# A change to a kernel

A Trainium2 kernel in raw Bass. Each change is traced through the code before it is run; then its result is given, and at the end why.

## The inputs

The reference program's inputs, by name, type and shape:

~~~text
x: float32 [8192, 128]
adj: int32 [8192, 8192]
L1_gnn_W: float32 [128, 128]
L1_gnn_a: float32 [256, 1]
L2_gnn_W: float32 [128, 128]
L2_gnn_a: float32 [256, 1]
L3_gnn_W: float32 [128, 128]
L3_gnn_a: float32 [256]
~~~

## The kernel

This version passes the check below. Parts that the changes do not touch are left out, as marked.

~~~python
from contextlib import ExitStack
import concourse.bass as bass
from concourse import mybir
F32 = mybir.dt.float32
BF16 = mybir.dt.bfloat16
FP8 = mybir.dt.float8e4
I32 = mybir.dt.int32
U32 = mybir.dt.uint32
U8 = mybir.dt.uint8
U16 = mybir.dt.uint16
ALU = mybir.AluOpType
ACT = mybir.ActivationFunctionType
AXX = mybir.AxisListType.X
P = 128
N = 8192
F = 128
T = N // P
WORD = 16
WPG = P // WORD
COLS = 2 * WPG
NW = N // WORD
EXPONENT = 0x7F800000
TOP_BIT = 2.0 ** WORD
MORE = 8
DEEP = 4
SLOTS = 24
SIZES = (12, 3, 2, 2, 5)
GROUPS = len(SIZES)
FIRST = [sum(SIZES[:g]) for g in range(GROUPS)]
SURE = 2
HALF = SLOTS // 2
LATER = 2
SRT = (SLOTS + 7) // 8 * 8
CI = 512
NC = N // CI
TC = CI // P
STORE_AT = (0, 1, 3, 5)
STORES = TC * len(STORE_AT)
TRB = 8
PIECES = 4
PW = N // PIECES
HT = PW // P // TRB
COUNT_AT = {2: (0, 1), 3: (2,), 4: (3,), 5: (4,), 6: (5,), 7: (6, 7)}
BIG = 3.0e38
LOWEST_AT = 8
XQ = 4
SPLIT_BEHIND = {1: (0,), 2: (1, 2), 3: (3,)}
EPS = 1e-5
THR = 1e-4
TINY = 1e-30
QJ = T // 4
SPREAD_AT = 51
THETA_AT = 56
RATIO_AT = 8
CHAIN = 2
LN_EXP = "natural_log_exp_and_others"
STEPS_SET = "sigmoid_and_others"
WR = 8
BATCH = 8
AR = BATCH + 2
AHEAD_AT = 1
LAG = BATCH + 2
STEEP = 2.0 ** 30
EXPO_AT = 50
XW_AT = 36
NORM = 8
BEHIND = 4
WARM = 4
WARM_UP = 20
GXP = 8
WEIGHED_FIRST = 3
OWN_FIRST = tuple(range(1, T, 2))
OWN_AT = {12: 8, 24: 24, 34: 40, 46: 56}
OWN = tuple(OWN_AT.values())
def hold(eng, sem, value):
    eng.wait_ge(sem, value)
    if not isinstance(value, int):
        eng.sem_inc(SPARE[0], 1)
SPARE = []
SEMS = []
def own_tiles(c):
    return OWN_FIRST if isinstance(c, int) and c == 0 else OWN
def act_tiles_before(c, j):
    here = sum(i not in own_tiles(c) for i in range(j))
    return here if isinstance(c, int) and c == 0 else c * (T - len(OWN)) + (here + len(OWN) - len(OWN_FIRST))
def own_tiles_before(c, j):
    here = sum(i in own_tiles(c) for i in range(j))
    return here if isinstance(c, int) and c == 0 else c * len(OWN) + (here + len(OWN_FIRST) - len(OWN))
def lift_bank(c, j):
    return sum(i not in own_tiles(c) for i in range(j)) % 2
class Phase:
    def __init__(self, nc):
        self.nc, self.all = nc, []
    def __enter__(self):
        SEMS[:] = [self.take]
        return self
    def take(self, name):
        self.all.append(self.nc.alloc_semaphore(name=name))
        return self.all[-1]
    def __exit__(self, *_):
        self.nc.all_engine_barrier()
        self.nc.clear_and_free_semaphores(self.all)
        self.nc.all_engine_barrier()
class Steps:
    def __init__(self, eng, sem, base=0):
        self.eng, self.sem, self.base, self.n = eng, sem, base, 0
    def did(self, ins):
        self.n += 1
        ins.then_inc(self.sem, 1)
    def settle(self):
        if self.base + self.n > 0:
            self.eng.wait_ge(self.sem, self.base + self.n)
    def do(self, ins):
        self.did(ins)
        self.settle()
class Count:
    def __init__(self, eng, sem, start=0):
        self.eng, self.sem, self.at, self.n = eng, sem, start, 0
    def wait(self, n=1):
        self.at += n
        if self.at > 0:
            self.eng.wait_ge(self.sem, self.at)
    def did(self, ins):
        self.n += 1
        ins.then_inc(self.sem, 1)
    def settle(self):
        n, self.n = self.n, 0
        self.wait(n)
    def do(self, ins):
        self.did(ins)
        self.settle()
class Tally:
    def __init__(self, eng, sem, start=0):
        self.eng, self.sem, self.n = eng, sem, 0
        self.reg = eng.alloc_register(f"tally_{sem.name}")
        eng.reg_mov(self.reg, start)
    def wait(self, n=1):
        self.eng.reg_add(self.reg, self.reg, n)
        hold(self.eng, self.sem, self.reg)
    def did(self, ins):
        self.n += 1
        ins.then_inc(self.sem, 1)
    def settle(self):
        n, self.n = self.n, 0
        self.wait(n)
    def do(self, ins):
        self.did(ins)
        self.settle()
def neighbour_max(nc, x, adj, mask_t, x_ext, nm, deg, consts, constants):
    ident_b, ident, powers, code_no, firsts, row_no, sel, found, due, stats = consts
    nohas = found
    with ExitStack() as ctx:
        sb = lambda n, s, d: ctx.enter_context(nc.sbuf_tensor(n, s, d))
        sem = SEMS[0]
        adjb = sb("adjb", [P, PIECES, PW], I32)
        stage = sb("stage", [P, 2, T, CI], FP8)
        lone = sb("lone", [P, 2, 2, CI], FP8)
        top = sb("top", [P, 2, CI], F32)
        merged = sb("merged", [P, CI], F32)
        ring = sb("ring", [P, SLOTS, F], F32)
        xs = sb("xs", [P, 3, T, F], BF16)
        codes = sb("codes", [P, NW], F32)
        opens = sb("opens", [P, T, WPG], F32)
        top_bit = sb("top_bit", [P, 1], F32)
        keys = sb("keys", [P, NW + (DEEP - 1) * MORE], F32)
        many = sb("many", [P, MORE], F32)
        many_no = sb("many_no", [P, MORE], I32)
        many_high = sb("many_high", [P, DEEP - 1, MORE], F32)
        srt = sb("srt", [P, SRT], F32)
        bit = stats[:, 0:SRT, 1].bitcast(I32)
        base = sb("base", [P, SRT], I32)
        pad = sb("pad", [P, SRT], F32)
        junk = stats[:, :, 0]
        idx = sb("idx", [P, 2, SRT], U32)
        need = sb("need", [P, 2, 4], BF16)
        need_i = sb("need_i", [1, 2, 4], I32)
        missed = sb("missed", [P, 1], F32)
        missed_all = sb("missed_all", [P, 1], F32)
        flag = sb("flag", [P, 1], I32)
        ones = sb("ones", [P, 1], BF16)
        tp = [ctx.enter_context(nc.psum_tensor(f"tp{i}", [P, TRB, P], BF16)) for i in range(2)]
        tally = ctx.enter_context(nc.psum_tensor("tally", [P, T, COLS], F32))
        first_ps = ctx.enter_context(nc.psum_tensor("first_ps", [P, 2, CI], F32))
        sums = ctx.enter_context(nc.psum_tensor("sums", [P, 2, CI], F32))
        cnt, code_ps, before = tally[:, :, COLS - 1], tally[:, :, 0:WPG], tally[:, :, WPG:COLS - 1]
        spare_sums = tally[:, :, :].rearrange("p t c -> p (t c)")[:, 0:2 * CI].rearrange("p (a n) -> p a n", a=2)
        sums_of = lambda n, lasts: spare_sums if lasts and n > TC * 2 and n % 2 else sums[:, :, :]
        turned_ps = tp[1][:, :, :].rearrange("p a b -> p (a b)").bitcast(F32)
        need_ps = tp[1][0:1, 0, 0:8].bitcast(F32)
        high = keys[:, 0:NW]
        low_half = adjb[:, :, :].bitcast(BF16).rearrange("p h (n two) -> p h n two", two=2)[:, :, :, 0]
        constants_on_pool, constants_on_vector, again = constants(merged)
        x_in = [sem(f"x_in{k}") for k in range(XQ)]
        sel_made = sem("sel_made")
        x_copied = sem("x_copied")
        x_back = sem("x_back")
        rows_step = sem("rows_step")
        x_added = sem("x_added")
        split = sem("split")
        low_ready = sem("low_ready")
        low_in = sem("low_in")
        adj_in = [sem(f"adj_in{h}") for h in range(PIECES)]
        transposed = sem("transposed")
        evacuated = sem("evacuated")
        stage_out = [sem("stage_out0"), sem("stage_out1")]
        counted = sem("counted")
        opens_made = sem("opens_made")
        opens_free = sem("opens_free")
        cnt_used = sem("cnt_used")
        first_made = sem("first_made")
        lone_made = sem("lone_made")
        need_made = sem("need_made")
        need_summed = sem("need_summed")
        need_in = sem("need_in")
        sums_ready = sem("sums_ready")
        sums_used = sem("sums_used")
        top_turned = sem("top_turned")
        top_merged = sem("top_merged")
        top_used = sem("top_used")
        dve_step = sem("dve_step")
        side_step = sem("side_step")
        ring_step = sem("ring_step")
        idx_ready = sem("idx_ready")
        upper_free = sem("upper_free")
        lower_free = sem("lower_free")
        rest_free = sem("rest_free")
        gathered = sem("gathered")
        blanked = sem("blanked")
        rest_ready = sem("rest_ready")
        missed_ready = sem("missed_ready")
        missed_shared = sem("missed_shared")
        flag_ready = sem("flag_ready")
        fb_adj = sem("fb_adj")
        fb_adj_used = sem("fb_adj_used")
        fb_x = sem("fb_x")
        fb_step = sem("fb_step")
        nm_done = sem("nm_done")
        block = ctx.enter_context(nc.Block())
        lim = xs[:, :, :, :].rearrange("p k t f -> p (k t f)").bitcast(F32)[:, 0:N]
        FJ = 32
        xb = stage[:, 0, :, :].rearrange("p a b -> p (a b)").bitcast(F32)[:, 0:FJ * F]
        fb_rows = stage[:, 1, :, :].rearrange("p a b -> p (a b)").bitcast(I32)
        tmp = stage[:, 0, :, :].rearrange("p a b -> p (a b)").bitcast(F32)[:, FJ * F:2 * FJ * F]
        x_again = adjb[:, :, :].rearrange("p h n -> p (h n)").bitcast(F32).rearrange("p (t f) -> p t f", f=F)
        lowest = codes[:, 0:T]
        bn = keys[:, 0:6 * T].rearrange("p (t s) -> p t s", s=6)
        @block.sync
        def _(sp):
            for h in range(PIECES):
                sp.dma_start(adjb[:, h, :], adj[0:P, h * PW:(h + 1) * PW]).then_inc(adj_in[h], 16)
            def rows(t):
                for h in range(PIECES):
                    hold(sp, transposed, (t - 1) * 8 + (h + 1) * HT)
                    sp.dma_start(adjb[:, h, :], adj[bass.ds(t * P, P), h * PW:(h + 1) * PW]).then_inc(adj_in[h], 16)
            for t in range(1, TC):
                for k in SPLIT_BEHIND[t]:
                    quarter = slice(k * T // XQ, (k + 1) * T // XQ)
                    sp.dma_start(nm[:, quarter, :], x.rearrange("(t p) f -> p t f", p=P)[:, quarter, :]).then_inc(x_in[k], 16)
                rows(t)
            with sp.Fori(TC, T) as t:
                rows(t)
            sp.wait_ge(transposed, T * 8)
            sp.dma_start(x_again, x.rearrange("(t p) f -> p t f", p=P)).then_inc(x_back, 16)
            sp.wait_ge(flag_ready, 1)
            more = sp.value_load(flag[0:1, 0:1], min_val=0, max_val=1)
            with sp.If(more != 0):
                with sp.Fori(0, T) as t:
                    hold(sp, fb_adj_used, t + 1)
                    sp.dma_start(fb_rows, adj[bass.ds(t * P, P), :]).then_inc(fb_adj, 16)
                    with sp.Fori(0, N // FJ) as s:
                        hold(sp, fb_step, (t * (N // FJ) + s) * 3 + 1)
                        sp.dma_start(
                            xb, x[bass.ds(s * FJ, FJ), :].rearrange("j f -> (j f)").partition_broadcast(P),
                        ).then_inc(fb_x, 16)
        @block.gpsimd
        def _(pool):
            constants_on_pool(pool)
            pool.wait_ge(adj_in[PIECES - 1], 16)
            pool.dma_start(x_ext[P:P + N, :], x).then_inc(x_copied, 16)
            pool.wait_ge(low_ready, 1)
            pool.dma_start(x_ext[0:P, :], top[:, 0, 0:F]).then_inc(low_in, 16)
            sel_steps = Steps(pool, sel_made)
            sel_steps.do(nc.gpsimd.memset(sel[:, :, :], 0.0))
            for k in range(3):
                rows = range(3 * k, (3, 6, 7)[k])
                for at in range(0, P, 32):
                    for r in rows:
                        sel_steps.do(nc.gpsimd.affine_select(out=sel[:, k, :], in_=sel[:, k, :], compare_op=ALU.not_equal, fill=1.0, base=-(at + r), pattern=[[0, 1]], channel_multiplier=1))
            pool.wait_ge(x_copied, 16)
            pool.wait_ge(low_in, 16)
            blanks = Tally(pool, blanked, 1)
            extra = Tally(pool, low_in, 16)
            pool.sem_inc(blanked, 1)
            for free in (upper_free, lower_free, rest_free):
                pool.sem_inc(free, 1)
            def gather(k, first, number, done):
                for s in range(first, first + number):
                    pool.indirect_dma_start(ring[:, s, :], None, x_ext,
                                            bass.IndirectOffsetOnAxis(ap=idx[:, k, s:s + 1], axis=0)).then_inc(done, 16)
            def report():
                extra.wait(0)
                blanks.wait(0)
                pool.sem_inc(rest_ready, 1)
            def tile(t, k, paced=True):
                def follow(part):
                    if paced:
                        hold(pool, transposed, t * 8 + LATER * 8 + part)
                hold(pool, idx_ready, t + 1)
                hold(pool, upper_free, t + 1)
                for part in range(2):
                    follow(part)
                    gather(k, HALF // 2 + 3 * part, 3, gathered)
                report()
                hold(pool, lower_free, t + 1)
                for part in range(3):
                    follow(2 + part)
                    gather(k, 2 * part, 2, gathered)
                hold(pool, rest_free, t + 1)
                gather(k, FIRST[1], SIZES[1], low_in)
                pool.reg_add(extra.reg, extra.reg, 16 * SIZES[1])
                hold(pool, need_in, t + 1)
                for g in range(SURE, GROUPS):
                    rows = pool.value_load(need_i[0:1, k, g - SURE:g - SURE + 1], min_val=0, max_val=P)
                    with pool.If(rows != 0):
                        gather(k, FIRST[g], SIZES[g], low_in)
                        pool.reg_add(extra.reg, extra.reg, 16 * SIZES[g])
                    with pool.If(rows == 0):
                        nc.gpsimd.memset(ring[:, FIRST[g]:FIRST[g] + SIZES[g], :], -BIG).then_inc(blanked, 1)
                        pool.reg_add(blanks.reg, blanks.reg, 1)
            with pool.Fori(0, T // 2 - 1) as it:
                tile(it * 2, 0)
                tile(it * 2 + 1, 1)
            tile(T - 2, 0, False)
            tile(T - 1, 1, False)
            report()
            pool.wait_ge(x_back, 16)
            for quad in range(NC - 1):
                at = slice(quad * TC, (quad + 1) * TC)
                pool.wait_ge(rows_step, quad + 1)
                nc.gpsimd.tensor_tensor(out=nm[:, at, :], in0=nm[:, at, :], in1=x_again[:, at, :], op=ALU.add).then_inc(x_added, 1)
            pool.wait_ge(missed_ready, 1)
            nc.gpsimd.partition_all_reduce(missed_all[:, :], missed[:, :], P, bass.bass_isa.ReduceOp.max).then_inc(missed_shared, 1)
        @block.scalar
        def _(act):
            act.sem_inc(evacuated, 2)
            act.wait_ge(opens_free, 1)
            def lone_pair(p, b):
                hold(act, first_made, p + 1)
                nc.scalar.activation(lone[:, b, :, :], first_ps[:, :, :], ACT.Relu, saturate=False).then_inc(lone_made, 1)
            def phase(t, q, k, turn=True, needs=True, pairs=None, quad=None):
                if 1 <= t <= T:
                    act.wait_ge(counted, t)
                    nc.scalar.activation(opens[:, :, 1:WPG], before, ACT.Relu, bias=top_bit[:, 0:1], scale=-TOP_BIT).then_inc(opens_made, 1)
                for e in range(8):
                    if turn:
                        if k == 0 and e == 0:
                            if quad > 0:
                                act.wait_ge(stage_out[q], quad * STORES * 16)
                        hold(act, transposed, t * 8 + e + 1)
                        nc.scalar.activation(stage[:, q, e * TRB:(e + 1) * TRB, k * P:(k + 1) * P],
                                             tp[e % 2][:, :, :].bitcast(U16), ACT.Sign, saturate=False).then_inc(evacuated, 1)
                    if e == 0 and needs:
                        hold(act, need_summed, t - 1)
                        nc.scalar.activation(need_i[0:1, k % 2, :], need_ps, ACT.Copy).then_inc(need_in, 1)
                    if pairs is not None and e + 1 in pairs[1]:
                        lone_pair(pairs[0] + e + 1, (e + 1) % 2)
                    if e in STORE_AT and t >= TC:
                        store(t // TC - 1, k * len(STORE_AT) + STORE_AT.index(e))
            def store(quad, piece):
                if piece == 0:
                    act.wait_ge(evacuated, 2 + (quad + 1) * TC * 8)
                g = T // STORES
                rows = mask_t[quad, :, piece * g * CI:(piece + 1) * g * CI]
                act.dma_start(rows, stage[:, quad % 2, piece * g:(piece + 1) * g, :].rearrange("p a b -> p (a b)").bitcast(U8)).then_inc(stage_out[quad % 2], 16)
            for k in range(TC):
                phase(k, 0, k, needs=k >= 2, pairs=(-8, {8}) if k == TC - 1 else None, quad=0)
            for k in range(TC):
                phase(TC + k, 1, k, pairs=(8 * k, set(range(1, 9))), quad=0)
            for it in range(1, NC // 2):
                for q in range(2):
                    for k in range(TC):
                        phase((it * 2 + q) * TC + k, q, k, pairs=((it * 2 + q - 1) * 32 + 8 * k, set(range(1, 9))), quad=it)
            for k in range(TC):
                phase(T + k, 0, k, turn=False, needs=k < 2, pairs=((NC - 1) * 32 + 8 * k, set(range(1, 9 if k < TC - 1 else 8))))
            for q in range(2):
                act.wait_ge(stage_out[q], NC // 2 * STORES * 16)
            act.wait_ge(missed_shared, 1)
            nc.scalar.activation(flag[:, :], missed_all[:, :], ACT.Copy).then_inc(flag_ready, 1)
        @block.tensor
        def _(pe):
            pe.wait_ge(again, 5)
            def turn(t, e):
                if e % HT == 0:
                    hold(pe, adj_in[e // HT], (t + 1) * 16)
                pe.wait_ge(evacuated, t * 8 + e + 1)
                for i in range(TRB):
                    j = (e * TRB + i) * P
                    last = nc.tensor.transpose(tp[e % 2][:, i, :], low_half[:, j // PW, j % PW:j % PW + P], ident_b[:, :])
                last.then_inc(transposed, 1)
            def rows_in_need(s, k, turns):
                hold(pe, evacuated, (s + 2) * 8 + 2 if turns else T * 8 + 2)
                hold(pe, need_made, s + 1)
                nc.tensor.matmul(need_ps, ones[:, :], need[:, k % 2, :], start=True, stop=True).then_inc(need_summed, 1)
            def count(q, k, e):
                for g in range(e * TRB, (e + 1) * TRB):
                    last = nc.tensor.matmul(tally[:, g, :], stage[:, q, g, k * P:(k + 1) * P], powers[:, :], start=True, stop=True)
                return last
            def firsts_of(p, q, n):
                hold(pe, lone_made, p)
                for a in range(2):
                    last = nc.tensor.matmul(first_ps[:, a, :], firsts[:, :], stage[:, q, 2 * n + a, :], start=True, stop=True)
                last.then_inc(first_made, 1)
            def sum_pair(p, b, n, lasts=False):
                hold(pe, lone_made, p + 1)
                if lasts and n == TC * 2 + 1:
                    pe.wait_ge(cnt_used, T + 1)
                hold(pe, sums_used, p if lasts and n > TC * 2 else p + 1)
                if p == 0:
                    pe.wait_ge(split, 5 * XQ)
                out = sums_of(n, lasts)
                for a in range(2):
                    for part_ in range(3):
                        last = nc.tensor.matmul(out[:, a, :], xs[:, part_, 2 * n + a, :], lone[:, b, a, :], start=(part_ == 0), stop=(part_ == 2))
                last.then_inc(sums_ready, 1)
            def turn_top(quad):
                hold(pe, top_merged, quad + 1)
                for k in range(TC):
                    last = nc.tensor.transpose(turned_ps[:, k * P:(k + 1) * P], merged[:, k * P:(k + 1) * P], ident[:, :])
                last.then_inc(top_turned, 1)
            def phase(t, q, k, turns=True, needs=True, quad=None, tops=True):
                for e in range(8):
                    if turns:
                        if e == 1 and needs:
                            hold(pe, need_in, t - 1)
                        if e == 1 and k == 0 and quad is not None and tops:
                            hold(pe, top_used, quad)
                        turn(t, e)
                    if e == 0 and needs:
                        rows_in_need(t - 2, k, turns)
                    n = 8 * k + e
                    if quad is not None:
                        p = quad * 32 + n
                        if k == 0 and e == 0 and tops:
                            firsts_of(p + 1, 1 - q, n + 1)
                            sum_pair(p, n % 2, n)
                            hold(pe, evacuated, t * 8 + 2 if turns else T * 8 + 2)
                            if needs:
                                hold(pe, need_in, t - 1)
                            turn_top(quad - 1)
                        else:
                            if n + 1 < 32:
                                firsts_of(p + 1, 1 - q, n + 1)
                            elif turns:
                                firsts_of(p + 1, q, 0)
                            sum_pair(p, n % 2, n, not turns)
                    elif k == TC - 1 and e == 7:
                        hold(pe, evacuated, t * 8 + 8 + 2)
                        for a in range(2):
                            last = nc.tensor.matmul(first_ps[:, a, :], firsts[:, :], stage[:, q, a, :], start=True, stop=True)
                        last.then_inc(first_made, 1)
                    if turns and e >= 2:
                        if e == 2:
                            hold(pe, cnt_used, t + 1)
                        hold(pe, evacuated, t * 8 + COUNT_AT[e][-1] + 1 + 2)
                        for block_ in COUNT_AT[e]:
                            last = count(q, k, block_)
                        if e == 7:
                            last.then_inc(counted, 1)
            for k in range(TC):
                phase(k, 0, k, needs=k >= 2)
            for k in range(TC):
                phase(TC + k, 1, k, quad=0, tops=False)
            for it in range(1, NC // 2):
                for q in range(2):
                    for k in range(TC):
                        phase((it * 2 + q) * TC + k, q, k, quad=it * 2 + q - 1)
            for k in range(TC):
                phase(T + k, 0, k, turns=False, needs=k < 2, quad=NC - 1)
            turn_top(NC - 1)
        @block.vector
        def _(dve):
            constants_on_vector(dve)
            dve.sem_inc(sums_used, 1)
            dve.sem_inc(cnt_used, 1)
            steps = Steps(dve, dve_step)
            side = Steps(dve, side_step)
            tree = Steps(dve, ring_step)
            nc.vector.memset(top[:, 0, 0:F], -BIG).then_inc(low_ready, 1)
            steps.do(nc.vector.memset(ones[:, :], 1.0))
            steps.do(nc.vector.memset(opens[:, :, :], TOP_BIT))
            nc.vector.memset(top_bit[:, :], TOP_BIT).then_inc(opens_free, 1)
            steps.do(nc.vector.memset(need[:, :, :], 0.0))
            def split_quarter(i):
                at = slice(i * T // XQ, (i + 1) * T // XQ)
                dve.wait_ge(x_in[i], 16)
                for k in range(3):
                    nc.vector.tensor_copy(xs[:, k, at, :], nm[:, at, :]).then_inc(split, 1)
                    dve.wait_ge(split, 5 * i + 2 * k + 1)
                    if k < 2:
                        nc.vector.tensor_tensor(out=nm[:, at, :], in0=nm[:, at, :], in1=xs[:, k, at, :], op=ALU.subtract).then_inc(split, 1)
                        dve.wait_ge(split, 5 * i + 2 * k + 2)
            def pair(p, n, lasts):
                sums = sums_of(n, lasts)
                if lasts and n > TC * 2:
                    hold(dve, sums_used, p + 1)
                hold(dve, sums_ready, p + 1)
                if n == 0:
                    nc.vector.tensor_copy(top[:, :, :], sums).then_inc(sums_used, 1)
                else:
                    nc.vector.tensor_tensor(out=top[:, :, :], in0=top[:, :, :], in1=sums, op=ALU.max).then_inc(sums_used, 1)
            def larger(to, first, second, number):
                tree.settle()
                return nc.vector.tensor_tensor(out=ring[:, to:to + number, :], in0=ring[:, first:first + number, :],
                                               in1=ring[:, second:second + number, :], op=ALU.max)
            def into(s, first, second):
                tree.settle()
                one = lambda i: nm[:, bass.ds(s, 1), :] if i is None else ring[:, i:i + 1, :]
                return nc.vector.tensor_tensor(out=nm[:, bass.ds(s, 1), :], in0=one(first), in1=one(second), op=ALU.max)
            def merge(quad):
                hold(dve, sums_used, (quad + 1) * (T // 2) + 1)
                nc.vector.tensor_tensor(out=merged[:, :], in0=top[:, 0, :], in1=top[:, 1, :], op=ALU.max).then_inc(top_merged, 1)
            def take_top(quad):
                hold(dve, top_turned, quad + 1)
                tiles = nm[:, bass.ds(quad * TC, TC), :].rearrange("p k f -> p (k f)")
                nc.vector.tensor_tensor(out=tiles, in0=tiles, in1=turned_ps, op=ALU.max).then_inc(top_used, 1)
            rows_done = Steps(dve, rows_step)
            def lowest_of(quad):
                at = slice(quad * TC, (quad + 1) * TC)
                rows_done.did(nc.vector.tensor_reduce(lowest[:, at], nm[:, at, :], axis=AXX, op=ALU.min))
            def between(n):
                if n == LOWEST_AT:
                    dve.wait_ge(top_used, NC - 1)
                    dve.wait_ge(lower_free, T - TC + 1)
                    dve.wait_ge(rest_free, T - TC + 1)
                if LOWEST_AT <= n < LOWEST_AT + NC - 1:
                    lowest_of(n - LOWEST_AT)
            def row_statistics():
                rows_done.settle()
                dve.wait_ge(x_added, NC - 1)
                for t in range(T):
                    rows_done.did(nc.vector.bn_stats(bn[:, t, :], nm[:, t, :]))
                rows_done.settle()
                for t in range(T):
                    rows_done.did(nc.vector.bn_aggr(stats[:, t, :], bn[:, t, :]))
                rows_done.settle()
            def phase(t, k, extracts=True, finishes=True, quad=None, tops=True):
                s = t - 1
                old = t - 3
                h = HALF
                tops = tops and quad is not None and k == 0
                def bits(ap):
                    return ap.bitcast(I32)
                def step(e):
                    if quad is not None:
                        pair(quad * 32 + 8 * k + e, 8 * k + e, quad == NC - 1)
                    if quad == NC - 1:
                        between(8 * k + e)
                x, y = codes[:, :], many[:, :]
                by_group = lambda ap: ap.rearrange("p (g w) -> p g w", w=WPG)
                if tops:
                    merge(quad - 1)
                if finishes:
                    hold(dve, gathered, (old + 1) * 16 * SIZES[0])
                    larger(0, 0, h // 2, h // 2).then_inc(upper_free, 1)
                if extracts:
                    hold(dve, counted, s + 1)
                    hold(dve, opens_made, s + 1)
                    steps.did(nc.vector.tensor_tensor(out=bits(by_group(high)), in0=bits(code_ps), in1=bits(opens[:, :, :]), op=ALU.bitwise_and))
                    side.did(nc.vector.tensor_scalar(junk, cnt, -1.0, 0.0, ALU.add, ALU.max))
                    side.did(nc.vector.tensor_reduce(deg[:, bass.ds(s, 1)], cnt, axis=AXX, op=ALU.add))
                if tops:
                    hold(dve, top_merged, quad)
                step(0)
                if tops:
                    take_top(quad - 1)
                if finishes:
                    hold(dve, upper_free, old + 2)
                    tree.did(larger(0, 0, h // 4, h // 4))
                if finishes:
                    tree.did(larger(0, 0, 1, 1))
                if extracts:
                    side.settle()
                    side.did(nc.vector.tensor_reduce(due[:, bass.ds(s, 1)], junk, axis=AXX, op=ALU.add))
                step(1)
                if extracts:
                    steps.settle()
                    side.settle()
                    nc.vector.tensor_tensor(out=by_group(x), in0=code_ps, in1=by_group(high), op=ALU.subtract).then_inc(cnt_used, 1)
                if finishes:
                    into(old, 0, 2).then_inc(lower_free, 1)
                if extracts:
                    hold(dve, cnt_used, s + 2)
                    steps.do(nc.vector.tensor_scalar(bits(high), bits(x), EXPONENT, None, ALU.bitwise_and))
                    steps.did(nc.vector.tensor_tensor(out=x, in0=x, in1=high, op=ALU.subtract))
                step(2)
                if extracts:
                    steps.settle()
                    steps.did(nc.vector.tensor_tensor(out=bits(x), in0=bits(x), in1=code_no[:, :], op=ALU.bitwise_or))
                    side.did(nc.vector.tensor_tensor(out=bits(high), in0=bits(high), in1=code_no[:, :], op=ALU.bitwise_or))
                    steps.settle()
                    steps.did(nc.vector.max(out=y, in_=x))
                step(3)
                if extracts:
                    steps.settle()
                    steps.did(nc.vector.tensor_scalar(many_no[:, :], bits(y), NW - 1, None, ALU.bitwise_and))
                if finishes:
                    hold(dve, rest_ready, old + 2)
                    tree.did(larger(h, h, h + h // 2, h // 2))
                if extracts:
                    steps.settle()
                    steps.did(nc.vector.tensor_tensor(out=bits(y), in0=bits(y), in1=many_no[:, :], op=ALU.bitwise_xor))
                if finishes:
                    tree.did(larger(h, h, h + h // 4, h // 4))
                for d in range(DEEP - 1):
                    if extracts:
                        steps.settle()
                        steps.did(nc.vector.tensor_scalar(bits(many_high[:, d, :]), bits(y), EXPONENT, None, ALU.bitwise_and))
                    if d == 0:
                        step(4)
                    if finishes and d == 1:
                        tree.did(larger(h, h, h + 1, 1))
                    if finishes and d == 2:
                        tree.did(larger(h, h, h + 2, 1))
                    if extracts:
                        steps.settle()
                        if d + 1 < DEEP - 1:
                            steps.did(nc.vector.tensor_tensor(out=y, in0=y, in1=many_high[:, d, :], op=ALU.subtract))
                        side.did(nc.vector.tensor_tensor(out=bits(keys[:, NW + d * MORE:NW + (d + 1) * MORE]), in0=bits(many_high[:, d, :]), in1=many_no[:, :], op=ALU.bitwise_or))
                if finishes:
                    tree.settle()
                    hold(dve, lower_free, old + 2)
                    into(old, None, h).then_inc(rest_free, 1)
                if extracts:
                    side.settle()
                    steps.settle()
                    steps.did(nc.vector.max(out=srt[:, 0:8], in_=keys[:, :]))
                step(5)
                for r in range(1, SRT // 8):
                    if extracts:
                        steps.settle()
                        steps.did(nc.vector.match_replace(out=keys[:, :], in_to_replace=srt[:, 8 * r - 8:8 * r], in_values=keys[:, :], imm_value=0.0))
                        steps.settle()
                        steps.did(nc.vector.max(out=srt[:, 8 * r:8 * r + 8], in_=keys[:, :]))
                    step(5 + r)
                if extracts:
                    steps.settle()
                    steps.did(nc.vector.tensor_scalar(bit, bits(srt[:, :]), 23, None, ALU.logical_shift_right))
                    steps.did(nc.vector.tensor_scalar(base[:, :], bits(srt[:, :]), NW - 1, 4, ALU.bitwise_and, ALU.logical_shift_left))
                    side.did(nc.vector.tensor_scalar(pad[:, :], srt[:, :], 1.0, TOP_BIT, ALU.is_ge, ALU.mult))
                    steps.settle()
                    steps.did(nc.vector.tensor_tensor(out=base[:, :], in0=base[:, :], in1=bit, op=ALU.add))
                    nc.vector.tensor_scalar(need[:, (k + 1) % 2, 0:GROUPS - SURE], srt[:, FIRST[SURE]:FIRST[-1] + 1:SIZES[SURE]], 1.0, None, ALU.is_ge).then_inc(need_made, 1)
                    side.settle()
                    side.did(nc.vector.tensor_reduce(found[:, bass.ds(s, 1)], pad[:, 0:SLOTS], axis=AXX, op=ALU.add))
                    steps.settle()
                    nc.vector.scalar_tensor_tensor(out=idx[:, (k + 1) % 2, :], in0=pad[:, :], scalar=row_no[:, 0:1], in1=base[:, :], op0=ALU.max, op1=ALU.min).then_inc(idx_ready, 1)
            for t in range(1, TC):
                phase(t, t, finishes=t >= 3)
                for i in SPLIT_BEHIND[t]:
                    split_quarter(i)
            dve.wait_ge(low_in, 16)
            for k in range(TC):
                phase(TC + k, k, quad=0, tops=False)
            for quad in range(2, NC):
                for k in range(TC):
                    phase(quad * TC + k, k, quad=quad - 1)
            for k in range(TC):
                phase(T + k, k, extracts=k < 1, finishes=k < 3, quad=NC - 1)
            merge(NC - 1)
            take_top(NC - 1)
            dve.wait_ge(top_used, NC)
            steps.settle()
            side.settle()
            steps.did(nc.vector.scalar_tensor_tensor(out=due[:, :], in0=due[:, :], scalar=TOP_BIT, in1=found[:, :], op0=ALU.mult, op1=ALU.not_equal))
            lowest_of(NC - 1)
            rows_done.settle()
            dve.wait_ge(x_back, 16)
            last = slice(T - TC, T)
            rows_done.did(nc.vector.tensor_tensor(out=nm[:, last, :], in0=nm[:, last, :], in1=x_again[:, last, :], op=ALU.add))
            steps.do(nc.vector.scalar_tensor_tensor(out=lowest, in0=lowest, scalar=0.0, in1=deg[:, :], op0=ALU.is_le, op1=ALU.mult))
            steps.do(nc.vector.tensor_scalar(lowest, lowest, 1.0, None, ALU.min))
            steps.do(nc.vector.tensor_tensor(out=due[:, :], in0=due[:, :], in1=lowest, op=ALU.max))
            nc.vector.tensor_reduce(missed[:, :], due[:, :], axis=AXX, op=ALU.max).then_inc(missed_ready, 1)
            steps.do(nc.vector.tensor_scalar(nohas[:, :], deg[:, :], 0.0, None, ALU.is_equal))
            row_statistics()
            dve.wait_ge(flag_ready, 1)
            for q in range(2):
                dve.wait_ge(stage_out[q], NC // 2 * STORES * 16)
            more = dve.value_load(flag[0:1, 0:1], min_val=0, max_val=1)
            with dve.If(more != 0):
                dve.sem_inc(fb_adj_used, 1)
                dve.sem_inc(fb_step, 1)
                chunks = N // FJ
# ... lines 694 to 719 left out
def attention_layer(nc, layer, W, a_src, a_dst, mask_t, X, nohas, stats, rstd, ident, lastrow, dest, out=None, row_scores=None):
    cut, fresh = layer == 1, layer <= 2
    with ExitStack() as ctx:
        sb = lambda n, s, d: ctx.enter_context(nc.sbuf_tensor(f"{n}_{layer}", s, d))
        names = [0]
        def sem(n):
            names[0] += 1
            return SEMS[0](f"{n}_{layer}")
        XT = sb("XT", [P, N], F32)
        GX = sb("GX", [P, T, F], F32)
# ... lines 730 to 733 left out
        D = sb("D", [P, 2], F32)
        nb = sb("nb", [P, 3], F32)
        E = sb("E", [P, T], F32)
        G = sb("G", [P, T], F32)
# ... lines 738 to 754 left out
        banks = [ctx.enter_context(nc.psum_tensor(f"bank{i}_{layer}", [P, 512], F32)) for i in range(8)]
        m = sb("m", [P, 2, T, CI], FP8)
        mask_in = [[sem(f"mask_in{b}{k}") for k in range(4)] for b in range(2)]
        def load_mask(sp, c, b, k):
            src = mask_t[bass.ds(c, 1), :, :].rearrange("c p (t n) -> p (c t) n", n=CI)
            sp.dma_start(m[:, b, k * QJ:(k + 1) * QJ, :].bitcast(U8), src[:, k * QJ:(k + 1) * QJ, :]).then_inc(mask_in[b][k], 16)
        with ExitStack() as pctx:
            psem = lambda n: SEMS[0](f"{n}_{layer}")
            psb = lambda n, s: pctx.enter_context(nc.sbuf_tensor(f"{n}_{layer}", s, F32))
            WT, A3, U3, sdh = psb("WT", [P, F]), psb("A3", [P, 3]), psb("U3", [P, 3]), psb("sdh", [P, T, 3])
            if cut:
                zcol = psb("zcol", [P, T])
                B = pctx.enter_context(nc.sbuf_tensor("B_1", [P, T], F32))
                low = pctx.enter_context(nc.sbuf_tensor("low_1", [P, 1], F32))
                rest = pctx.enter_context(nc.sbuf_tensor("rest_1", [P, T], F32))
# ... lines 770 to 779 left out
            NG = T // 4
            @block.sync
            def _(sp):
                sp.dma_start(Wn[:, :], W).then_inc(w_in, 16)
                sp.dma_start(A3[:, 0:1], a_src).then_inc(w_in, 16)
                sp.dma_start(A3[:, 1:2], a_dst).then_inc(w_in, 16)
                for b in range(2):
                    for k in range(4):
                        load_mask(sp, b, b, k)
                if not cut:
                    sp.wait_ge(sd_rows, 1)
                    sp.dma_start(row_scores.rearrange("(t p) -> t p", p=P), turned_scores[:, :]).then_inc(sd_out, 16)
                    sp.wait_ge(sd_out, 16)
            @block.gpsimd
            def _(pool):
                pool.wait_ge(dm_sb, 1)
                nc.gpsimd.partition_all_reduce(D[:, 0:1 + cut], dm[:, 0:1 + cut], P, bass.bass_isa.ReduceOp.max).then_inc(d_all, 1)
            @block.tensor
            def _(pe):
                def weights():
                    pe.wait_ge(w_in, 48)
                    nc.tensor.transpose(banks[4][:, 0:P], Wn[:, :], ident[:, :]).then_inc(wt_ps, 1)
                    pe.wait_ge(wt_sb, 2)
                    nc.tensor.matmul(banks[5][:, 0:3], WT[:, :], A3[:, :], start=True, stop=True).then_inc(u_ps, 1)
                    if not cut:
                        pe.wait_ge(cm_sb, 1)
                        nc.tensor.matmul(banks[7][:, 0:F], cm[:, :], Wn[:, :], start=True, stop=True).then_inc(wa_ps, 1)
                    pe.wait_ge(u_sb, 2)
                def scores(g):
                    pe.wait_ge(ev, g + 1)
                    for t in range(4 * g, 4 * g + 4):
                        last = nc.tensor.matmul(banks[6][:, 3 * t:3 * t + 3], XT[:, t * P:(t + 1) * P], U3[:, :], start=True, stop=True)
                    return last
                def keep_warm(number):
                    halves = ident[:, :].bitcast(BF16)
                    for _ in range(number):
                        nc.tensor.matmul(banks[5][:, 0:2 * P], halves[:, 0:P], halves, start=True, stop=True)
                keep_warm(WARM_UP)
# ... lines 818 to 862 left out
            def _(dve):
                s = Steps(dve, step)
                def normalise(g):
                    for t in range(g * NORM, (g + 1) * NORM):
                        last = nc.vector.tensor_scalar(X[:, t, :], X[:, t, :], stats[:, t, 0:1], rstd[:, t:t + 1], ALU.subtract, ALU.mult)
                    last.then_inc(x_ready, 1)
# ... lines 869 to 934 left out
                if cut:
# ... lines 936 to 938 left out
                    for src, at, out in ((B, 0, "km"), (G, 3, "km")):
                        s.do(nc.vector.tensor_copy(rest[:, :], src[:, :]))
                        for k in range(3):
                            part = dest[out][:, :, at + k]
                            s.do(nc.vector.tensor_copy(part, rest[:, :]))
                            s.do(nc.vector.tensor_tensor(out=rest[:, :], in0=rest[:, :], in1=part, op=ALU.subtract))
                    s.do(nc.vector.tensor_copy(dest["kg"][:, :, 0:3], dest["km"][:, :, 0:3]))
                    s.do(nc.vector.tensor_scalar(dest["kg"][:, :, 3:6], dest["km"][:, :, 3:6], -1.0, None, ALU.mult))
# ... lines 947 to 999 left out
        PO = CI // 2
        made = [0]
        def written_out(chunk, end, say_last=False):
            for c in range(NC):
                if say_last and c == NC - 1:
                    chunk(c, c % 2, False, True)
                else:
                    chunk(c, c % 2, c == 0)
            end(NC - 1, 1)
        def chunks(eng, chunk, end, say_last=False):
            chunk(0, 0, True)
            with eng.Fori(0, NC // 2 - 1) as it:
                chunk(it * 2 + 1, 1, False)
                chunk(it * 2 + 2, 0, False)
            if say_last:
                chunk(NC - 1, 1, False, True)
            else:
                chunk(NC - 1, 1, False)
            end(NC - 1, 1)
        @block.sync
        def _(sp):
            def store(c):
                hold(sp, x_normed, (c + 1) * TC)
                col = bass.ds(c * TC, TC)
                sp.dma_start(out.rearrange("(t p) f -> p t f", p=P)[:, col, :], X[:, col, :]).then_inc(out_written, 16)
            def load_rows(c, b):
                sp.dma_start(z[:, b, :], row_scores[bass.ds(c * CI, CI)].partition_broadcast(P)).then_inc(z_in[b], 16)
# ... lines 1027 to 1046 left out
                def next_parts(c):
                    nc.gpsimd.tensor_copy(now[:, :, :], colparts[:, bass.ds(c * TC, TC), :]).then_inc(now_made, 1)
                def next_rowq(c):
                    nc.gpsimd.tensor_copy(rowq[:, :, :], qz[:, bass.ds(c * TC, TC), :]).then_inc(rowq_made, 1)
# ... lines 1051 to 1069 left out
            def _(pool):
                def for_lone(c, b):
                    nc.gpsimd.tensor_tensor(out=lone_part[:, b, :, :], in0=mean_w[:, :].unsqueeze(1).to_broadcast([P, TC, F]),
                                            in1=nohas[:, bass.ds(c * TC, TC)].unsqueeze(2).to_broadcast([P, TC, F]), op=ALU.mult).then_inc(lone_made, 1)
                for b in range(2):
                    for_lone(b, b)
                with pool.Fori(0, NC // 2 - 1) as it:
                    for b in range(2):
                        hold(pool, post_used, it * 2 + b + 2)
                        for_lone(it * 2 + b + 2, b)
        @block.tensor
        def _(pe):
            def row_terms(c):
                if cut and (not isinstance(c, int) or c > 0):
                    hold(pe, th_done, c)
                nc.tensor.matmul(row_bank[:, :], Urep[:, :], XT[:, bass.ds(c * CI, CI)], start=True, stop=True).then_inc(z_ps, 1)
            def turn_parts(c):
                if not isinstance(c, int) or c > 0:
                    hold(pe, den_taken, c)
                hold(pe, now_made, c + 1)
                for k in range(TC):
                    last = nc.tensor.transpose(parts_ps[:, k * P:(k + 1) * P], now[:, k, :], ident16[:, :])
                last.then_inc(parts_turned, 1)
# ... lines 1093 to 1107 left out
            def lifted_scores(c, b, j):
                if j == 0:
                    hold(pe, parts_made, c + 1)
                if j % QJ == 0:
                    hold(pe, mask_in[b][j // QJ], (c - b + 2) * 8)
                hold(pe, g_made, act_tiles_before(c, j) + 1)
                out = lift_ps[lift_bank(c, j)]
                nc.tensor.matmul(out[:, :], three[:, :], parts[:, :], start=True, stop=False)
                nc.tensor.matmul(out[:, :], lift[:, :], m[:, b, j, :], start=False, stop=True).then_inc(lifted, 1)
# ... lines 1117 to 1127 left out
            def ahead_of(c, b, state, scores):
                while state[0] < scores or (scores == T and state[1] < T):
                    if state[0] < T:
                        if state[0] not in own_tiles(c):
                            lifted_scores(c, b, state[0])
                        state[0] += 1
                    if state[0] - state[1] >= LAG or state[0] == T:
                        denominators(c, b, state[1])
                        state[1] += BATCH
            def turn_sums(c):
                hold(pe, den_sb, c + 1)
                if not isinstance(c, int) or c > 0:
                    hold(pe, post_used, c)
                for k in range(TC):
                    last = nc.tensor.matmul(den_ps[:, 3 * k:3 * k + 3], den7[:, k * P:(k + 1) * P], dest["sel"][:, :, 0], start=True, stop=True)
                last.then_inc(den_turned, 1)
            def turn_limits(c):
                hold(pe, limit_made, (c + 1) * TC)
                hold(pe, z_made, c + 1)
                for k in range(TC):
                    last = nc.tensor.transpose(theta_ps[:, k * P:(k + 1) * P], limit[:, k:k + 1].to_broadcast([P, P]), ident[:, :])
                last.then_inc(theta_turned, 1)
# ... lines 1150 to 1185 left out
            def take(c, b):
                hold(act, w_used, WR + (c + 1) * T)
                hold(act, num_used, c + 1)
                nc.scalar.activation(num[:, :], acc[b][:, :], ACT.Copy).then_inc(num_ready, 1)
            def expo(c):
                hold(act, mn_done, c + 1)
                nc.scalar.activation(ex, ex, ACT.Exp).then_inc(ex_done, 1)
            def spread(c):
                hold(act, mv_made, (c + 1) * TC)
                nc.scalar.activation(rs[:, :], mv[:, :, 1], ACT.Ln, bias=epsc[:, 0:1]).then_inc(rs_made, 1)
                hold(act, rs_made, c * 2 + 1)
                nc.scalar.activation(rs[:, :], rs[:, :], ACT.Exp, scale=-0.5).then_inc(rs_made, 1)
# ... lines 1198 to 1211 left out
            def row_values(c, b):
                hold(act, parts_turned, c + 1)
                nc.scalar.activation(parts[0:3, :], parts_ps[:, :], ACT.Copy).then_inc(parts_made, 1)
                hold(act, q_used, c + 1)
                hold(act, z_ps, c + 1)
                nc.scalar.activation(qb[:, b, :], row_bank[:, :], ACT.Relu, bias=D[:, 0:1]).then_inc(z_made, 1)
                hold(act, z_made, c + 1)
                nc.scalar.activation(qb[:, b, :], qb[:, b, :], ACT.Exp, scale=-0.8).then_inc(q_ready, 1)
            def take_xw(c):
                hold(act, post_ps, c + 1)
                nc.scalar.activation(hp[:, :, :].rearrange("p k f -> p (k f)"), xw[:, :], ACT.Copy).then_inc(xw_made, 1)
# ... lines 1223 to 1261 left out
            def cut_chunk(c, b, first):
                if first:
                    row_values(0, 0)
                    limits(0, 0)
                row_values(c + 1, 1 - b)
                if not first:
                    take(c - 1, 1 - b)
                limits(c + 1, 1 - b, None if first else c - 1)
            def end(c, b):
                take(c, b)
                expo(c)
                if not cut:
                    spread(c)
# ... lines 1275 to 1303 left out
            def ratio_step(c, b, k):
                if k == 0:
                    hold(dve, chain, c * CHAIN + 2)
                    post_steps.do(nc.vector.tensor_scalar(safe[:, :], den[:, :], TINY, None, ALU.max))
                elif k == 1:
                    post_steps.do(nc.vector.reciprocal(safe[:, :], safe[:, :]))
                else:
                    nc.vector.tensor_tensor(out=ratio[:, b, :], in0=den3[:, :, 2], in1=safe[:, :], op=ALU.mult).then_inc(ratio_made, 1)
# ... lines 1312 to 1355 left out
            def standardise(c):
                hold(dve, rs_made, c * 2 + 2)
                hold(dve, mv_made, (c + 1) * TC)
                for k in range(TC):
                    xk = X[:, bass.ds(c * TC + k, 1), :].rearrange("p o f -> p (o f)")
                    nc.vector.tensor_scalar(xk, xk, mv[:, k, 0:1], rs[:, k:k + 1], ALU.subtract, ALU.mult).then_inc(x_normed, 1)
            def weigh(i):
                at = slice(i * GXP, (i + 1) * GXP)
                wide = F if cut else F - 1
                nc.vector.tensor_tensor(out=GX[:, at, 0:wide], in0=X[:, at, 0:wide], in1=G[:, at].unsqueeze(2).to_broadcast([P, GXP, wide]), op=ALU.mult).then_inc(gx_made, 1)
                if not cut:
                    nc.vector.tensor_copy(GX[:, at, F - 1], G[:, at]).then_inc(gx_made, 1)
            def own_mask(c, b, j):
                hold(dve, q_ready, c + 1)
                hold(dve, mask_in[b][j // QJ], wait_of(c, b))
                hold(dve, g_used, c * T + j + 1)
                nc.vector.scalar_tensor_tensor(out=above[:, j % AR, :], in0=qb[:, b, :], scalar=E[:, j:j + 1], in1=m[:, b, j, :],
                                               op0=ALU.is_le, op1=ALU.mult, saturate=False).then_inc(own_made, 1)
# ... lines 1374 to 1386 left out
                    def keep(j):
                        if j % QJ == 0:
                            hold(dve, mask_in[b][j // QJ], wait_of(c, b))
                        nc.vector.scalar_tensor_tensor(out=u[:, j % 4, :], in0=theta[:, b, :], scalar=E[:, j:j + 1], in1=m[:, b, j, :],
                                                       op0=ALU.is_le, op1=ALU.mult, saturate=False).then_inc(u_made, 1)
# ... lines 1392 to 1424 left out
            def wait_of(c, b):
                return (c - b + 2) * 8
            def end(c, b):
                post(c, b)
                post_rest(c, b)
                if not cut:
                    standardise(c)
            written_out(chunk, end, True)
def program(nc, x, adj, W1, a1, W2, a2, W3, a3, out):
    mask_t = nc.dram_tensor("mask_t", [NC, P, T * CI], U8, kind="Internal").ap()
    x_ext = nc.dram_tensor("x_ext", [N + P, F], F32, kind="Internal").ap()
    row_scores = nc.dram_tensor("row_scores", [2, N], F32, kind="Internal").ap()
    with ExitStack() as ctx:
        SPARE[:] = [ctx.enter_context(nc.semaphore("spare"))]
        sb = lambda n, s, d: ctx.enter_context(nc.sbuf_tensor(n, s, d))
        X = sb("X", [P, T, F], F32)
# ... lines 1441 to 1447 left out
        with Phase(nc), ExitStack() as c0:
            sb0 = lambda n, s, d: c0.enter_context(nc.sbuf_tensor(n, s, d))
# ... lines 1450 to 1508 left out
_INS = ["x", "adj", "L1_gnn_W", "L1_gnn_a", "L2_gnn_W", "L2_gnn_a", "L3_gnn_W", "L3_gnn_a"]
def kernel(**inputs):
# ... lines 1511 to 1515 left out
    for name in _INS:
# ... lines 1517 to 1520 left out
        args.append(nc.dram_tensor(f"in_{name}", a.shape, mybir.dt.from_np(a.dtype), kind="ExternalInput").ap())
    out = nc.dram_tensor("out", (N, F), F32, kind="ExternalOutput").ap()
# ... lines 1523 to 1526 left out
~~~

## The check

Each version is built for the chip and then run in the instruction-level simulator with its race detector on. The run must end, and the outputs must be finite and agree with the reference within bounds. A version can fail by a data race, a semaphore race, a deadlock, NaN or inf, wrong values, a read of memory that it has not written, or a refusal by the build. The simulator fills memory that was never written with NaN and refuses most reads of bytes that still belong to an earlier tile.

## Change 1, to the kernel above

~~~diff
--- before.py
+++ after.py
@@ -224,7 +224,7 @@
         upper_free = sem("upper_free")
         lower_free = sem("lower_free")
         rest_free = sem("rest_free")
-        gathered = sem("gathered")
+        gathered = [sem("gathered0"), sem("gathered1")]
         blanked = sem("blanked")
         rest_ready = sem("rest_ready")
         missed_ready = sem("missed_ready")
@@ -301,6 +301,8 @@
                 extra.wait(0)
                 blanks.wait(0)
                 pool.sem_inc(rest_ready, 1)
+            def landed(t, n):
+                hold(pool, gathered[(n - 1) % 2], (t * (SIZES[0] // 2) + (n + 1) // 2) * 16)
             def tile(t, k, paced=True):
                 def follow(part):
                     if paced:
@@ -309,14 +311,22 @@
                 hold(pool, upper_free, t + 1)
                 for part in range(2):
                     follow(part)
-                    gather(k, HALF // 2 + 3 * part, 3, gathered)
+                    for i in range(3):
+                        if 3 * part + i >= 2:
+                            landed(t, 3 * part + i - 1)
+                        gather(k, HALF // 2 + 3 * part + i, 1, gathered[(3 * part + i) % 2])
                 report()
                 hold(pool, lower_free, t + 1)
                 for part in range(3):
                     follow(2 + part)
-                    gather(k, 2 * part, 2, gathered)
+                    for i in range(2):
+                        landed(t, HALF // 2 + 2 * part + i - 1)
+                        gather(k, 2 * part + i, 1, gathered[i])
                 hold(pool, rest_free, t + 1)
-                gather(k, FIRST[1], SIZES[1], low_in)
+                for i in range(SIZES[1]):
+                    if i < 2:
+                        landed(t, HALF + i - 1)
+                    gather(k, FIRST[1] + i, 1, low_in)
                 pool.reg_add(extra.reg, extra.reg, 16 * SIZES[1])
                 hold(pool, need_in, t + 1)
                 for g in range(SURE, GROUPS):
@@ -560,7 +570,8 @@
                 if tops:
                     merge(quad - 1)
                 if finishes:
-                    hold(dve, gathered, (old + 1) * 16 * SIZES[0])
+                    for number in gathered:
+                        hold(dve, number, (old + 1) * 16 * (SIZES[0] // 2))
                     larger(0, 0, h // 2, h // 2).then_inc(upper_free, 1)
                 if extracts:
                     hold(dve, counted, s + 1)
~~~

### Trace

1. Hunks in order.
 - `gathered` becomes a list of two semaphores, `gathered0` and `gathered1`.
 - The Pool block gains `landed(t, n)`, a wait on `gathered[(n - 1) % 2]`.
 - `tile` now issues the twelve `SIZES[0]` gathers one at a time, alternating the two semaphores. A `landed` wait stands before most of them, and two stand before the `SIZES[1]` gathers on `low_in`.
 - The Vector `phase` waits on both semaphores for `(old + 1) * 16 * 6` in place of one for `(old + 1) * 16 * 12`.
 - `ring`, `idx`, `x_ext` and all slot numbers keep their shapes. No SBUF or PSUM is added, and the semaphore count rises by one.

2. Upper gathers: does each `landed` name a gather already issued? Let g = 3*part + i, from 0 to 5, be the gather's index. It goes to slot 6 + g on semaphore g % 2. For g >= 2 the call is `landed(t, g - 1)`, on semaphore (g - 2) % 2 = g % 2, with value `(t * 6 + g // 2) * 16`.
 - t = 0, g = 2: `gathered0` >= 16, met by g = 0.
 - g = 3: `gathered1` >= 16, met by g = 1.
 - g = 4: `gathered0` >= 32, met by g = 0 and 2.
 - g = 5: `gathered1` >= 32, met by g = 1 and 3.
 Each wait names the previous gather on the same semaphore, already issued. At most one gather is in flight per semaphore.

3. Lower gathers have index 6 + 2*part + i and go to slot 2*part + i, on `gathered[i]`, which matches the index parity. The call is `landed(t, 6 + 2*part + i - 1)`.
 - part 0, i 0: n = 5, semaphore 0, value (6t + 3)*16. Indices 0, 2, 4 make three increments of 16 there.
 - part 0, i 1: n = 6, semaphore 1, value (6t + 3)*16 (7 // 2 = 3), met by 1, 3, 5.
 - part 2, i 0: n = 9, semaphore 0, (6t + 5)*16, met by 0, 2, 4, 6, 8.
 - part 2, i 1: n = 10, semaphore 1, (6t + 5)*16, met by 1, 3, 5, 7, 9.
 No off-by-one appears.

4. Tile boundary: g = 0 and g = 1 of the next tile have no wait of their own. Can they overlap gathers 10 and 11 on the same semaphores? Before the `FIRST[1]` gathers, i = 0 runs `landed(t, 11)`: semaphore 0, (6t + 6)*16. i = 1 runs `landed(t, 12)`: semaphore 1, 13 // 2 = 6, so (6t + 6)*16. With `SIZES[1]` = 3 both trips run. Tile t therefore ends with both semaphores at exactly 96(t + 1), and tile t + 1 starts from there. For t = 30 the end value is 2976 on each; for t = 63 it is 6144. The total matches six gathers of 16 per semaphore per tile.

5. Could a wait be met by different increments? The Trainium skill warns that two DMAs in flight sharing one semaphore can let an intermediate threshold pass before the earlier one has landed, and says only the full 16 means all the data is there. Steps 2 to 4 leave one gather in flight per semaphore at every `landed`, so each threshold is reachable only by the full 16 of the named gather. Without the split, an intermediate wait on one semaphore would have been ambiguous; here it is not.

6. `low_in` still takes three gathers at once, plus the conditional groups. Does anything wait at an intermediate value there? `extra.wait(0)` in `report()` uses the running total in `extra.reg`: 16 at the start, plus 16*3 per tile, plus the taken groups. `report()` runs in the next tile before any further `low_in` gather, so it waits for the whole issued sum. The loop still issues three gathers, and `16 * SIZES[1]` = 48 agrees. The Vector wait `dve.wait_ge(low_in, 16)` asks for the first copy. Pool itself waits `low_in` 16 before any gather, so that wait too can be met only by that copy.

7. Vector side: `for number in gathered: hold(dve, number, (old + 1) * 16 * (SIZES[0] // 2))`. Here `old` is a Python integer. First use is t = 3, old = 0: both >= 96. Last is t = 66, old = 63: both >= 6144. Could tile old + 1 add increments before the wait is met, making it ambiguous? Tile old + 1 passes `hold(pool, upper_free, t + 1)` with t = old + 1, needing `upper_free` >= old + 2. That comes from the initial 1 plus old + 1 `larger(0, 0, h // 2, h // 2)` calls, the last of them behind these very waits. So 96(old + 1) is reached only by tile old's twelve gathers.

8. Data hazards on `ring` and `idx`. `larger(0, 0, 6, 6)` reads slots 0 to 11, filled by the twelve gathers; both waits cover all of them. Slots 6 to 11 are rewritten after `upper_free`, slots 0 to 5 after `lower_free`, slots 12 to 14 after `rest_free`. None of these moved ahead of its gathers. Does the Vector engine overwrite `idx` while a gather reads it? In phase t it writes `idx[:, (k + 1) % 2, :]` for s = t - 1, last used by tile s - 2 = old. In the same phase it has waited both `gathered` semaphores at tile old and `rest_ready` >= old + 2, which covers the `low_in` gathers of that tile. The reads are ordered.

9. Deadlock? Every `landed` waits only on a DMA that Pool issued earlier in its own stream. A DMA does not wait on semaphores, by the Trainium skill, and it needs no later Pool step. `report()` still stands after the upper gathers and before `lower_free`, so the chain Pool `rest_ready`, Vector `rest_free`, Pool is in its former order. `need_in` is awaited after `landed(t, 12)`; those gathers can land without it. No cycle is added.

10. Values inside the `Fori`: t = it*2 gives `(t * 6 + c) * 16`, a scaled sum. The same kind is used in `(t * (N // FJ) + s) * 3 + 1` on the sync queue, so the expression form is accepted there. About twelve more `hold`s per tile also raise `SPARE[0]`, on which no printed line waits. How many registers the builder spends on them cannot be read from the page, so that is left as residual uncertainty. The last two tiles use plain integers.

11. Names: `landed` sees `gathered` from the enclosing function, and the `number` loop variable does not reach the `number` parameter of `larger`. Every printed use of `gathered` is indexed or iterated. Lines 694 to 719 are left out and begin after the fallback's opening; nothing printed suggests a use there. Both semaphores go through `Phase.take`, so they are cleared after the barrier, by when the Vector engine has waited 6144 on each.

12. Weighing: no fault was found. The riskiest new access is the intermediate wait on a DMA semaphore. It is closed by the alternation `gathered[(3 * part + i) % 2]` with `landed` naming the previous gather on the same semaphore, and at the tile boundary by `if i < 2: landed(t, HALF + i - 1)`. The forecast is a pass, slower because gathers are throttled to two in flight.

Verdict before the run: it passes the check (chance of passing: 91 in 100).

### Result

The version passed the check. It also gave the right result on a Trainium2 chip.

## Why change 1 passed

A near version failed with a semaphore race:

~~~text
SemaphoreRace: Pool (I-391) waits for semaphore $145 gathered >= 16, which can be met by Pool (I-380) (incremented it to 16) and also by Pool (I-383) (incremented it to 32): on hardware the wait may pass after either.
~~~

From that version to this one:

~~~diff
--- before.py
+++ after.py
@@ -225,5 +225,5 @@
         lower_free = sem("lower_free")
         rest_free = sem("rest_free")
-        gathered = sem("gathered")
+        gathered = [sem("gathered0"), sem("gathered1")]
         blanked = sem("blanked")
         rest_ready = sem("rest_ready")
@@ -303,5 +303,5 @@
                 pool.sem_inc(rest_ready, 1)
             def landed(t, n):
-                hold(pool, gathered, (t * SIZES[0] + n) * 16)
+                hold(pool, gathered[(n - 1) % 2], (t * (SIZES[0] // 2) + (n + 1) // 2) * 16)
             def tile(t, k, paced=True):
                 def follow(part):
@@ -315,5 +315,5 @@
                         if 3 * part + i >= 2:
                             landed(t, 3 * part + i - 1)
-                        gather(k, HALF // 2 + 3 * part + i, 1, gathered)
+                        gather(k, HALF // 2 + 3 * part + i, 1, gathered[(3 * part + i) % 2])
                 report()
                 hold(pool, lower_free, t + 1)
@@ -322,5 +322,5 @@
                     for i in range(2):
                         landed(t, HALF // 2 + 2 * part + i - 1)
-                        gather(k, 2 * part + i, 1, gathered)
+                        gather(k, 2 * part + i, 1, gathered[i])
                 hold(pool, rest_free, t + 1)
                 for i in range(SIZES[1]):
@@ -571,5 +571,6 @@
                     merge(quad - 1)
                 if finishes:
-                    hold(dve, gathered, (old + 1) * 16 * SIZES[0])
+                    for number in gathered:
+                        hold(dve, number, (old + 1) * 16 * (SIZES[0] // 2))
                     larger(0, 0, h // 2, h // 2).then_inc(upper_free, 1)
                 if extracts:
~~~

The riskiest place is a wait at an intermediate value of a DMA semaphore while another gather on it is unfinished.

The near version shows it. There `landed` waited on `(t * SIZES[0] + n) * 16` of one `gathered`. The first `landed(0, 1)` asks for 16 with gathers 0 and 1 both issued. That fits the message: `gathered >= 16` can be met by I-380 or by I-383, so the wait does not show that the intended gather landed. The Trainium skill's DMA page agrees: engines of a DMA count up independently, and two DMAs in flight on one semaphore can fill the count early. It asks for one semaphore per in-flight slot.

Here gather g uses `gathered[g % 2]`. Before g = 2 to 11, `landed(t, g - 1)` waits for gather g - 2, the previous one on that semaphore. At the tile's end `landed(t, 11)` and `landed(t, 12)` bring both to 96(t + 1), so gathers 0 and 1 of the next tile find nothing pending on them. Only the named gather can meet a wait. Vector's `(old + 1) * 16 * (SIZES[0] // 2)` asks for the same totals: 96 first, 6144 last. The chip run also gave the right result.

The trace in hindsight. Steps 2 to 5 decided it, and the recounted thresholds hold: 16, 16, 32, 32 in the first upper gathers, then (6t + 3)·16, (6t + 5)·16 and 96(t + 1). Step 5 even names the near version's fault.

Step 12 is false in "gathers are throttled to two in flight": that bound covers only the twelve `SIZES[0]` gathers. The `low_in` ones carry no such limit, with three always and up to 3 + 2 + 2 + 5 = 12 pending beside them. The "slower" there is not run.

Step 10 left the builder's registers open, and step 11 guessed at lines 694 to 719; the passing build and run settle both for this version.

To carry over. When waits are added between DMAs that share a completion semaphore, check at each wait that every increment it does not count is ordered after the wait or after the increments it counts, across the loop boundary too; alternating semaphores needs the count recomputed at every waiter.
